# A change to a kernel

A Trainium2 kernel in raw Bass. Each change is traced through the code before it is run; then its result is given, and at the end why.

## The kernel

This version passes the check below.

~~~python
from contextlib import ExitStack
import numpy as np
import concourse.bass as bass
from concourse import mybir
F32 = mybir.dt.float32
F32R = mybir.dt.float32r
I32 = mybir.dt.int32
ALU = mybir.AluOpType
ACT = mybir.ActivationFunctionType
P = 128
FIELDS = 26
VECS = FIELDS + 1
SLOT = 32
PER_MM = P // SLOT
QS = P // PER_MM
TILES_PER_CHUNK = 2
FGROUP = 4
LOOKED_UP = [2, 3, 7, 9, 10, 18]
GROUPS = [[0, 4, 8, 12], [1, 6, 11, 16], [5, 13, 21], [14, 20, 26], [15, 17, 19], [22, 23, 24, 25]]
GATHERED = [f for group in GROUPS for f in group if f < FIELDS]
assert sorted(GATHERED + LOOKED_UP) == list(range(FIELDS))
BANK = 512
PAIRS = FIELDS * VECS // 2
OFFSET = [f * FIELDS - f * (f - 1) // 2 for f in range(FIELDS)]
GRAM_Q = 8
def dlrm_tower(nc, x, ids, lookup_ids, tables, w1, b1, w2, b2, w3, y):
    B, D = x.shape
    T = B // P
    CHUNKS = T // TILES_PER_CHUNK
    H1, H2 = w1.shape[1], w2.shape[1]
    M1, M2 = H1 // P, H2 // P
    NCOL = TILES_PER_CHUNK * P
    SQ = TILES_PER_CHUNK * QS
    PAIR_CHUNKS = [(c, min(P, PAIRS - c)) for c in range(0, PAIRS, P)]
    K1 = len(PAIR_CHUNKS) + 1
    ROWS = tables[LOOKED_UP[0]].shape[0]
    KT = -(-ROWS // P)
    KP = ROWS // KT
    assert all(tables[f].shape[0] == ROWS == KT * KP for f in LOOKED_UP)
    NL = len(LOOKED_UP)
    ONEHOTS = NL // 2
    assert NL == 2 * ONEHOTS
    x_v = x.rearrange("(p t) d -> p t d", t=T)
    ids_v = ids.rearrange("(p t) f -> p t f", t=T)
    y_v = y.rearrange("(p t) o -> p (t o)", t=T)
    with ExitStack() as ctx:
        def sb(name, shape, dt=F32):
            return ctx.enter_context(nc.sbuf_tensor(name, shape, dt))
        def ps(name, shape):
            return ctx.enter_context(nc.psum_tensor(name, shape, F32))
        def sem(name):
            return ctx.enter_context(nc.semaphore(name))
        idx = [sb(f"idx{s}", [P, FIELDS], I32) for s in range(2)]
        rows = [sb(f"rows{s}", [P, len(GATHERED) + 1, D]) for s in range(2)]
        place = {f: n for n, f in enumerate(GATHERED + [FIELDS])}
        vecs = sb("vecs", [P, TILES_PER_CHUNK, QS, PER_MM, SLOT])
        staged = [sb(f"staged{b}", [P, KT * D]) for b in range(2)]
        table_hi = sb("table_hi", [KP, NL, KT, D], F32R)
        table_lo = sb("table_lo", [KP, NL, KT, D], F32R)
        row_no_i = sb("row_no_i", [KP, KT], I32)
        row_no = sb("row_no", [KP, KT])
        ids_bc = [sb(f"ids_bc{h}", [KP, ONEHOTS, NCOL], I32) for h in range(2)]
        onehot = sb("onehot", [KP, ONEHOTS, KT, NCOL], F32R)
        gram = sb("gram", [P, FIELDS, TILES_PER_CHUNK, QS])
        inter = sb("inter", [SQ, PER_MM, PAIRS])
        pairs_hi = sb("pairs_hi", [P, len(PAIR_CHUNKS), NCOL], F32R)
        pairs_lo = sb("pairs_lo", [P, len(PAIR_CHUNKS), NCOL], F32R)
        dense_next = sb("dense_next", [P, NCOL])
        dense_hi = sb("dense_hi", [P, NCOL], F32R)
        dense_lo = sb("dense_lo", [P, NCOL], F32R)
        hid1 = [sb(f"hid1_{b}", [P, NCOL]) for b in range(2)]
        hid1_hi = sb("hid1_hi", [P, M1, NCOL], F32R)
        hid1_lo = sb("hid1_lo", [P, M1, NCOL], F32R)
        hid2 = sb("hid2", [P, M2, NCOL])
        w1_hi = sb("w1_hi", [P, K1, H1], F32R)
        w1_lo = sb("w1_lo", [P, K1, H1], F32R)
        w2_hi = sb("w2_hi", [P, M1, H2], F32R)
        w2_lo = sb("w2_lo", [P, M1, H2], F32R)
        w3_sb = sb("w3_sb", [P, M2])
        b1_sb = sb("b1_sb", [P, M1])
        b2_sb = sb("b2_sb", [P, M2])
        y_sb = sb("y_sb", [P, T])
        ident = sb("ident", [P, P])
        tr_ps = [ps(f"tr_ps{b}", [P, FGROUP, P]) for b in range(2)]
        gram_ps = [ps(f"gram_ps{b}", [P, 2, BANK]) for b in range(2)]
        tower_ps = [ps(f"tower_ps{b}", [P, BANK]) for b in range(2)]
        weights_loaded = sem("weights_loaded")
        staged_loaded = [sem(f"staged_loaded{b}") for b in range(2)]
        staged_hi = sem("staged_hi")
        staged_split = sem("staged_split")
        hi_ready = sem("hi_ready")
        hid1_split = sem("hid1_split")
        row_no_done = sem("row_no_done")
        row_no_ready = sem("row_no_ready")
        ids_bc_loaded = [sem(f"ids_bc_loaded{h}") for h in range(2)]
        onehot_ready = [sem(f"onehot_ready{n}") for n in range(ONEHOTS)]
        idx_loaded = [sem(f"idx_loaded{s}") for s in range(2)]
        rows_loaded = [[sem(f"rows_loaded{s}_{g}") for g in range(len(GROUPS))] for s in range(2)]
        dense_loaded = [sem(f"dense_loaded{s}") for s in range(2)]
        rows_free = [sem(f"rows_free{s}") for s in range(2)]
        ident_zeroed = sem("ident_zeroed")
        ident_ready = sem("ident_ready")
        pads_ready = sem("pads_ready")
        dense_ready = sem("dense_ready")
        tr_ready = sem("tr_ready")
        tr_evac = [sem(f"tr_evac{b}") for b in range(2)]
        gram_ready = sem("gram_ready")
        gram_evac = [sem(f"gram_evac{b}") for b in range(2)]
        tower_ready = sem("tower_ready")
        tower_evac = [sem(f"tower_evac{b}") for b in range(2)]
        y_stored = sem("y_stored")
        pool_gate = sem("pool_gate")
        pe_gate = sem("pe_gate")
        NG = len(GROUPS)
        TRS = NL + TILES_PER_CHUNK * NG
        DENSE_USE = NL + [FIELDS in group for group in GROUPS].index(True)
        assert NG % 2 == 0
        TR_USES = TRS // 2
        GR = QS // GRAM_Q
        GRS = TILES_PER_CHUNK * GR
        ZGROUPS = [list(range(f, min(f + FGROUP, FIELDS))) for f in range(0, FIELDS, FGROUP)]
        SPLITS = 1 + len(PAIR_CHUNKS)
        N_Z = len(ZGROUPS)
        rows_of = lambda s: [("rows", s, g) for g in range(NG)]
        grams_of = lambda s: [("gram", s, r) for r in range(GR)]
        samples = [("samples", n) for n in range(N_Z)]
        pairs = [("pairs", c) for c in range(len(PAIR_CHUNKS))]
        layer1s, layer2s = [("layer1", m) for m in range(M1)], [("layer2", m) for m in range(M2)]
        layer3s = [("layer3", s) for s in range(TILES_PER_CHUNK)]
        def between(a, b):
            out, used = [], 0
            for n, step in enumerate(a):
                out.append(step)
                until = len(b) * (n + 1) // len(a)
                out += b[used:until]
                used = until
            return out
        TOWER = samples + pairs + layer1s + layer2s + layer3s
        ROUND = (between(rows_of(0), samples) + between(grams_of(0), pairs) + between(rows_of(1), layer1s)
                 + between(grams_of(1), layer2s + layer3s))
        N_P = len(PAIR_CHUNKS)
        AT_P = N_Z
        AT_1 = AT_P + N_P
        AT_2 = AT_1 + M1
        AT_3 = AT_2 + M2
        USES = AT_3 + TILES_PER_CHUNK
        assert USES % 2 == 0 and TRS % 2 == 0 and GRS % 2 == 0
        def chunks_of_w1(c, n):
            return [(w1_hi[0:n, c, :], w1_lo[0:n, c, :], w1[c * P:c * P + n, :])]
        pair_rows = [chunks_of_w1(c, size)[0] for c, (at, size) in enumerate(PAIR_CHUNKS)]
        dense_rows = (w1_hi[:, K1 - 1, :], w1_lo[:, K1 - 1, :], w1[PAIRS:PAIRS + D, :])
        LOADS = [[(table_hi[:, n].rearrange("p k d -> p (k d)"), table_lo[:, n].rearrange("p k d -> p (k d)"),
                   tables[f].rearrange("(p k) d -> p (k d)", k=KT))] for n, f in enumerate(LOOKED_UP)]
        w1_parts = pair_rows + [dense_rows]
        LOADS += [w1_parts[c:c + 2] for c in range(0, K1, 2)]
        LOADS += [[(w2_hi[:, c, :], w2_lo[:, c, :], w2[c * P:(c + 1) * P, :]) for c in range(M1)]]
        def staged_at(load):
            at = 0
            for hi, lo, src in LOADS[load]:
                rows_, cols = src.shape
                yield staged[load % 2][0:rows_, at:at + cols], hi, lo, src
                at += cols
        def staged_count(load):
            return 16 * sum(len(LOADS[n]) for n in range(load % 2, load + 1, 2))
        def lookup_out(n):
            return tr_ps[n % 2][:, 0:TILES_PER_CHUNK, :]
        block = ctx.enter_context(nc.Block())
        @block.sync
        def _(sp):
            def load_ids_bc(h, chunk):
                sp.dma_start(ids_bc[h][:], lookup_ids[h * ONEHOTS:(h + 1) * ONEHOTS, bass.ds(chunk * NCOL, NCOL)]
                             .unsqueeze(0).to_broadcast([KP, ONEHOTS, NCOL])).then_inc(ids_bc_loaded[h], 16)
            def load_tiles(i):
                for s in range(TILES_PER_CHUNK):
                    sp.wait_ge(rows_free[s], i + 1)
                    t = bass.ds(i * TILES_PER_CHUNK + s, 1)
                    sp.dma_start(idx[s][:], ids_v[:, t, :].rearrange("p a f -> p (a f)")).then_inc(idx_loaded[s], 16)
                    sp.dma_start(rows[s][:, place[FIELDS], :],
                                 x_v[:, t, :].rearrange("p a d -> p (a d)")).then_inc(dense_loaded[s], 16)
            load_tiles(0)
            load_ids_bc(0, 0)
            for n in range(len(LOADS)):
                if n >= 2:
                    sp.wait_ge(staged_split, n - 1)
                for dst, _, _, src in staged_at(n):
                    sp.dma_start(dst, src).then_inc(staged_loaded[n % 2], 16)
                if n == 1:
                    load_ids_bc(1, 0)
            with sp.Fori(1, CHUNKS) as i:
                for h in range(2):
                    sp.wait_ge(onehot_ready[ONEHOTS - 1], 2 * i - 1 + h)
                    load_ids_bc(h, i)
                load_tiles(i)
            for b in range(2):
                sp.wait_ge(tower_evac[b], CHUNKS * USES // 2 + 1)
            sp.dma_start(y_v, y_sb[:]).then_inc(y_stored, 16)
            sp.wait_ge(y_stored, 16)
        @block.gpsimd
        def _(pool):
            pool.memset(ident[:], 0.0).then_inc(ident_zeroed, 1)
            pool.wait_ge(ident_zeroed, 1)
            pool.affine_select(out=ident[:], in_=ident[:], compare_op=ALU.not_equal, fill=1.0, base=0,
                               pattern=[[-1, P]], channel_multiplier=1).then_inc(ident_ready, 1)
            pool.iota(row_no_i[:], pattern=[[1, KT]], base=0, channel_multiplier=KT).then_inc(row_no_done, 1)
            for s in range(2):
                pool.memset(vecs[:, s, :, :, VECS:SLOT], 0.0).then_inc(pads_ready, 1)
            with pool.Fori(0, CHUNKS) as i:
                for s in range(TILES_PER_CHUNK):
                    pool.wait_ge(rows_free[s], i + 1)
                    pool.wait_ge(idx_loaded[s], 16 * i + 16)
                    pool.sem_inc(pool_gate)
                    for g, group in enumerate(GROUPS):
                        for f in group:
                            if f < FIELDS:
                                pool.indirect_dma_start(
                                    out=rows[s][:, place[f], :], out_offset=None, in_=tables[f][:, :],
                                    in_offset=bass.IndirectOffsetOnAxis(ap=idx[s][:, f:f + 1], axis=0),
                                ).then_inc(rows_loaded[s][g], 16)
        @block.tensor
        def _(pe):
            for s in range(2):
                pe.sem_inc(rows_free[s])
            pe.wait_ge(ident_ready, 1)
            def look_up(i, first=False):
                for n in range(NL):
                    pe.wait_ge(tr_evac[n % 2], TR_USES * i + n // 2 + 1)
                    pe.wait_ge(onehot_ready[n % ONEHOTS], 2 * i + n // ONEHOTS + 1)
                    if first:
                        pe.wait_ge(staged_split, n + 1)
                    products = [(part, k) for part in (table_hi, table_lo) for k in range(KT)]
                    for part, k in products:
                        last = nc.tensor.matmul(lookup_out(n), part[:, n, k, :], onehot[:, n % ONEHOTS, k, :],
                                                start=(part, k) == products[0], stop=(part, k) == products[-1])
                    last.then_inc(tr_ready, 1)
            def transpose_rows(i, s, g):
                group = GROUPS[g]
                n = NL + s * NG + g
                pe.wait_ge(rows_loaded[s][g], 16 * len([f for f in group if f < FIELDS]) * (i + 1))
                if FIELDS in group:
                    pe.wait_ge(dense_loaded[s], 16 * (i + 1))
                pe.wait_ge(tr_evac[n % 2], TR_USES * i + n // 2 + 1)
                for k, f in enumerate(group):
                    last = nc.tensor.transpose(tr_ps[n % 2][:, k, :], rows[s][:, place[f], :], ident[:])
                last.then_inc(tr_ready, 1)
            def gram_products(i, s, r):
                if r == 0:
                    for b in range(2):
                        pe.wait_ge(tr_evac[b], TR_USES * i + (NL + (s + 1) * NG + 1 - b) // 2 + 1)
                n = s * GR + r
                pe.wait_ge(gram_evac[n % 2], 2 * (GRS // 2 * i + n // 2 + 1))
                for k in range(GRAM_Q):
                    q = r * GRAM_Q + k
                    o = gram_ps[n % 2][:, k // 4, (k % 4) * PER_MM * FIELDS:(k % 4 + 1) * PER_MM * FIELDS]
                    last = nc.tensor.matmul(o, vecs[:, s, q, :, :].rearrange("p j f -> p (j f)"),
                                            vecs[:, s, q, :, 0:FIELDS], start=True, stop=True)
                    if q == 0:
                        last.then_inc(rows_free[s], 1)
                last.then_inc(gram_ready, 1)
            def tower_bank(i, n):
                pe.wait_ge(tower_evac[n % 2], USES // 2 * i + n // 2 + 1)
                return tower_ps[n % 2]
            def tower_evacuated(i, n):
                for b in range(2):
                    pe.wait_ge(tower_evac[b], USES // 2 * i + (n + 1 - b) // 2 + 1)
            def samples_up(i, n):
                if n == 0:
                    for b in range(2):
                        pe.wait_ge(gram_evac[b], 2 * (GRS // 2 * (i + 1) + 1))
                o = tower_bank(i, n)
                pe.sem_inc(pe_gate)
                for k, f in enumerate(ZGROUPS[n]):
                    last = nc.tensor.transpose(o[0:SQ, k * P:(k + 1) * P],
                                               gram[:, f, :, :].rearrange("p s q -> p (s q)"), ident[:])
                last.then_inc(tower_ready, 1)
            def pairs_up(i, c):
                if c == 0:
                    tower_evacuated(i, AT_P)
                at, size = PAIR_CHUNKS[c]
                o = tower_bank(i, AT_P + c)
                pe.sem_inc(pe_gate)
                for j in range(PER_MM):
                    last = nc.tensor.transpose(o[0:size, j * SQ:(j + 1) * SQ], inter[:, j, at:at + size],
                                               ident[0:SQ, 0:SQ])
                last.then_inc(tower_ready, 1)
            def products(out, terms):
                for n, (w, x) in enumerate(terms):
                    last = nc.tensor.matmul(out, w, x, start=n == 0, stop=n == len(terms) - 1)
                last.then_inc(tower_ready, 1)
            def layer1(i, m):
                if m == 0:
                    pe.wait_ge(dense_ready, i + 1)
                    tower_evacuated(i, AT_1)
                o = tower_bank(i, AT_1 + m)
                terms = []
                for c, (at, size) in enumerate(PAIR_CHUNKS + [(PAIRS, D)]):
                    w_hi, w_lo = (w[0:size, c, m * P:(m + 1) * P] for w in (w1_hi, w1_lo))
                    x_hi, x_lo = ((pairs_hi[0:size, c, :], pairs_lo[0:size, c, :]) if at < PAIRS
                                  else (dense_hi[:], dense_lo[:]))
                    terms += [(w_hi, x_hi), (w_hi, x_lo), (w_lo, x_hi)]
                products(o[:, 0:NCOL], terms)
            def layer2(i, m):
                if m == 0:
                    pe.wait_ge(hid1_split, M1 * (i + 1) + 2)
                o = tower_bank(i, AT_2 + m)
                terms = []
                for c in range(M1):
                    w_hi, w_lo = (w[:, c, m * P:(m + 1) * P] for w in (w2_hi, w2_lo))
                    terms += [(w_hi, hid1_hi[:, c, :]), (w_hi, hid1_lo[:, c, :]), (w_lo, hid1_hi[:, c, :])]
                products(o[:, 0:NCOL], terms)
            def layer3(i, s):
                if s == 0:
                    tower_evacuated(i, AT_3)
                o = tower_bank(i, AT_3 + s)
                for c in range(M2):
                    last = nc.tensor.matmul(o[:, 0:1], hid2[:, c, s * P:(s + 1) * P], w3_sb[:, c:c + 1],
                                            start=c == 0, stop=c == M2 - 1)
                last.then_inc(tower_ready, 1)
            def chunk(i, first=False, last=False):
                for stage, *at in ROUND:
                    if stage == "rows":
                        transpose_rows(i, *at)
                    elif stage == "gram":
                        gram_products(i, *at)
                    elif not first:
                        tower(i - 1, stage, *at)
                if not last:
                    look_up(i + 1)
            def tower(i, stage, n):
                {"samples": samples_up, "pairs": pairs_up, "layer1": layer1, "layer2": layer2,
                 "layer3": layer3}[stage](i, n)
            look_up(0, first=True)
            chunk(0, first=True)
            pe.wait_ge(staged_split, len(LOADS))
            pe.wait_ge(weights_loaded, 16 * 3)
            with pe.Fori(1, CHUNKS - 1) as i:
                chunk(i)
            chunk(CHUNKS - 1, last=True)
            for step in TOWER:
                tower(CHUNKS - 1, *step)
        def evacuate(eng, copy, relu, mine, quads, make_onehots=None, subtract=None):
            act_too = subtract is None
            assert act_too == (mine == DENSE_USE % 2)
            def split_load(load):
                parts = list(staged_at(load))
                if act_too:
                    eng.wait_ge(staged_loaded[load % 2], staged_count(load))
                    for whole, hi, lo, _ in parts:
                        last = copy(hi, whole)
                    last.then_inc(staged_hi, 1)
                else:
                    eng.wait_ge(staged_hi, load + 1)
                    for whole, hi, lo, _ in parts:
                        last = subtract(lo, whole, hi)
                    last.then_inc(staged_split, 1)
            def evac_lookups(i):
                for n in range(NL):
                    if n % 2 == mine:
                        eng.wait_ge(tr_ready, TRS * i + n + 1)
                        out = vecs[:, :, :, :, LOOKED_UP[n]].rearrange("p s q j -> p s j q")
                        src = lookup_out(n).rearrange("p s (j q) -> p s j q", j=PER_MM)
                        copy(out, src).then_inc(tr_evac[mine], 1)
                    if make_onehots and n < ONEHOTS:
                        eng.wait_ge(tr_ready, TRS * i + n + 1)
                        for k in range(KT):
                            make_onehots(i, 1, n, k)
            def evac_rows(i, s, g):
                group = GROUPS[g]
                n = NL + s * NG + g
                if n % 2 != mine:
                    return
                step = group[1] - group[0]
                eng.wait_ge(tr_ready, TRS * i + n + 1)
                out = vecs[:, s, :, :, group[0]:group[-1] + 1:step].rearrange("p q j f -> p f j q")
                src = tr_ps[mine][:, 0:len(group), :].rearrange("p f (j q) -> p f j q", j=PER_MM)
                if group[-1] == FIELDS:
                    copy(dense_next[:, s * P:(s + 1) * P], tr_ps[mine][:, len(group) - 1, :])
                copy(out, src).then_inc(tr_evac[mine], 1)
            def evac_gram(i, s, r):
                n = s * GR + r
                eng.wait_ge(gram_ready, GRS * i + n + 1)
                for j in quads:
                    quad = slice(j * SLOT, (j + 1) * SLOT)
                    src = gram_ps[n % 2][quad, :, 0:4 * PER_MM * FIELDS].rearrange(
                        "p b (k j f) -> p b k j f", k=4, j=PER_MM)[:, :, :, j, :]
                    out = gram[quad, :, s, r * GRAM_Q:(r + 1) * GRAM_Q].rearrange(
                        "p f (b k) -> p b k f", b=2)
                    last = copy(out, src)
                last.then_inc(gram_evac[n % 2], 1)
            def keep_dense(i):
                if act_too:
                    eng.wait_ge(tr_evac[mine], TR_USES * i + (NL + TILES_PER_CHUNK * NG + 1 - mine) // 2 + 1)
                    copy(dense_hi[:], dense_next[:]).then_inc(hi_ready, 1)
                else:
                    eng.wait_ge(hi_ready, SPLITS * i + 1)
                    subtract(dense_lo[:], dense_next[:], dense_hi[:]).then_inc(dense_ready, 1)
            def evac_tower(i, stage, at):
                n = {"samples": 0, "pairs": AT_P, "layer1": AT_1, "layer2": AT_2, "layer3": AT_3}[stage] + at
                o = tower_ps[n % 2]
                if stage == "pairs":
                    size = PAIR_CHUNKS[at][1]
                    src = o[0:size, 0:NCOL].rearrange("p (j s q) -> p j s q", j=PER_MM, s=TILES_PER_CHUNK)
                    hi, lo = (part[0:size, at, :].rearrange("p (s j q) -> p j s q", s=TILES_PER_CHUNK, j=PER_MM)
                              for part in (pairs_hi, pairs_lo))
                    if act_too:
                        eng.wait_ge(tower_ready, USES * i + n + 1)
                        copy(hi, src).then_inc(hi_ready, 1)
                    else:
                        eng.wait_ge(hi_ready, SPLITS * i + at + 2)
                        subtract(lo, src, hi).then_inc(tower_evac[n % 2], 1)
                    return
                if stage == "layer1":
                    bias = b1_sb[:, at:at + 1]
                    if act_too:
                        eng.wait_ge(tower_ready, USES * i + n + 1)
                        relu(hid1_hi[:, at, :], o[:, 0:NCOL], bias)
                        eng.wait_ge(hid1_split, M1 * i + at + 1)
                        relu(hid1[at % 2][:], o[:, 0:NCOL], bias).then_inc(tower_evac[n % 2], 1)
                    else:
                        eng.wait_ge(tower_evac[n % 2], USES // 2 * i + n // 2 + 2)
                        subtract(hid1_lo[:, at, :], hid1[at % 2][:], hid1_hi[:, at, :]).then_inc(hid1_split, 1)
                    return
                if n % 2 != mine:
                    return
                eng.wait_ge(tower_ready, USES * i + n + 1)
                if stage == "samples":
                    for k, f in enumerate(ZGROUPS[at]):
                        src = o[0:SQ, k * P:(k + 1) * P].rearrange("p (j f) -> p j f", j=PER_MM)
                        last = copy(inter[:, :, OFFSET[f]:OFFSET[f] + FIELDS - f], src[:, :, f + 1:VECS])
                elif stage == "layer2":
                    last = relu(hid2[:, at, :], o[:, 0:NCOL], b2_sb[:, at:at + 1])
                else:
                    last = copy(y_sb[:, bass.ds(i * TILES_PER_CHUNK + at, 1)], o[:, 0:1])
                last.then_inc(tower_evac[mine], 1)
            def chunk(i, first=False, last=False):
                if first:
                    eng.wait_ge(weights_loaded, 16 * 3)
                    for load in range(NL, len(LOADS)):
                        split_load(load)
                else:
                    keep_dense(i - 1)
                made = 0
                for at_step, (stage, *at) in enumerate(ROUND):
                    if stage == "rows":
                        evac_rows(i, *at)
                    elif stage == "gram":
                        evac_gram(i, *at)
                    elif not first:
                        evac_tower(i - 1, stage, *at)
                    if make_onehots and not last and at_step >= NG:
                        until = ONEHOTS * KT * (at_step + 1 - NG) // (len(ROUND) - NG)
                        for step in range(made, until):
                            make_onehots(i + 1, 0, step // KT, step % KT)
                        made = until
                if not last:
                    evac_lookups(i + 1)
            for evac in (tr_evac[mine], gram_evac[0], gram_evac[1], tower_evac[mine], hid1_split):
                eng.sem_inc(evac)
            for load in range(NL):
                split_load(load)
            evac_lookups(0)
            eng.wait_ge(pads_ready, 2)
            chunk(0, first=True)
            with eng.Fori(1, CHUNKS - 1) as i:
                chunk(i)
            chunk(CHUNKS - 1, last=True)
            keep_dense(CHUNKS - 1)
            for step in TOWER:
                evac_tower(CHUNKS - 1, *step)
        @block.vector
        def _(dve):
            def copy(o, a):
                return nc.vector.tensor_copy(o, a)
            def relu(o, a, bias):
                return nc.vector.tensor_scalar(o, a, bias, 0.0, ALU.add, ALU.max)
            dve.wait_ge(row_no_done, 1)
            nc.vector.tensor_copy(row_no[:], row_no_i[:]).then_inc(row_no_ready, 1)
            dve.wait_ge(row_no_ready, 1)
            def make_onehots(i, h, o, k):
                if o == 0 and k == 0:
                    dve.wait_ge(ids_bc_loaded[h], 16 * (i + 1))
                made = nc.vector.tensor_scalar(onehot[:, o, k, :], ids_bc[h][:, o, :], row_no[:, k:k + 1], None,
                                               ALU.is_equal)
                if k == KT - 1:
                    made.then_inc(onehot_ready[o], 1)
            for o in range(ONEHOTS):
                for k in range(KT):
                    make_onehots(0, 0, o, k)
            def subtract(o, a, b):
                return nc.vector.tensor_tensor(o, a, b.bitcast(F32), ALU.subtract)
            evacuate(dve, copy, relu, 0, [0], make_onehots, subtract)
        @block.scalar
        def _(act):
            with nc.allow_non_contiguous_dma(reason="biases and W_top3 one value per partition"):
                act.dma_start(w3_sb[:], w3.rearrange("(c p) o -> p (c o)", p=P)).then_inc(weights_loaded, 16)
                act.dma_start(b1_sb[:], b1.rearrange("(c p) -> p c", p=P)).then_inc(weights_loaded, 16)
                act.dma_start(b2_sb[:], b2.rearrange("(c p) -> p c", p=P)).then_inc(weights_loaded, 16)
            def copy(o, a):
                return nc.scalar.activation(o, a, ACT.Copy)
            def relu(o, a, bias):
                return nc.scalar.activation(o, a, ACT.Relu, bias=bias)
            evacuate(act, copy, relu, 1, [1, 2, 3])
def kernel(**inputs):
    import numpy as _np
    import concourse.bacc as _bacc
    from concourse import mybir as _mybir
    from concourse.bass_utils import run_bass_kernel_spmd as _run
    nc = _bacc.Bacc("TRN2", target_bir_lowering=False, num_devices=1)
    arrays, aps = {}, {}
    for name, a in inputs.items():
        a = _np.ascontiguousarray(a)
        arrays[f"in_{name}"] = a
        aps[name] = nc.dram_tensor(f"in_{name}", a.shape, _mybir.dt.from_np(a.dtype), kind="ExternalInput").ap()
    order = _np.ascontiguousarray(inputs["ids"]).reshape(P, -1, FIELDS)[:, :, LOOKED_UP].transpose(2, 1, 0)
    arrays["in_lookup_ids"] = _np.ascontiguousarray(order).reshape(len(LOOKED_UP), -1)
    lookup_ids = nc.dram_tensor("in_lookup_ids", arrays["in_lookup_ids"].shape, _mybir.dt.int32, kind="ExternalInput").ap()
    y = nc.dram_tensor("out_y", (inputs["ids"].shape[0], 1), _mybir.dt.float32, kind="ExternalOutput").ap()
    dlrm_tower(nc, aps["r_dense_x"], aps["ids"], lookup_ids, [aps[f"tbl_{f}"] for f in range(FIELDS)],
               aps["W_top1"], aps["b_top1"], aps["W_top2"], aps["b_top2"], aps["W_top3"], y)
    return _run(nc, [arrays], core_ids=[0]).results[0]["out_y"]
~~~

## The check

Each version is built for the chip and then run in the instruction-level simulator with its race detector on. The run must end, and the outputs must be finite and agree with the reference within bounds. A version can fail by a data race, a semaphore race, a deadlock, NaN or inf, wrong values, a read of memory that it has not written, or a refusal by the build. The simulator fills memory that was never written with NaN and refuses most reads of bytes that still belong to an earlier tile.

## Change 1, to the kernel above

~~~diff
--- before.py
+++ after.py
@@ -21,7 +21,8 @@
 assert sorted(GATHERED + LOOKED_UP) == list(range(FIELDS))
 BANK = 512
 PAIRS = FIELDS * VECS // 2
-OFFSET = [f * FIELDS - f * (f - 1) // 2 for f in range(FIELDS)]
+FIRST_PAIR = [f * (f - 1) // 2 for f in range(VECS)]
+GRAM_M = P - SLOT + FIELDS
 GRAM_Q = 8
 def dlrm_tower(nc, x, ids, lookup_ids, tables, w1, b1, w2, b2, w3, y):
     B, D = x.shape
@@ -62,7 +63,7 @@
         ids_bc = [sb(f"ids_bc{h}", [KP, ONEHOTS, NCOL], I32) for h in range(2)]
         onehot = sb("onehot", [KP, ONEHOTS, KT, NCOL], F32R)
         gram = sb("gram", [P, FIELDS, TILES_PER_CHUNK, QS])
-        inter = sb("inter", [SQ, PER_MM, PAIRS])
+        inter = sb("inter", [P, TILES_PER_CHUNK, FIRST_PAIR[-1] + SLOT])
         pairs_hi = sb("pairs_hi", [P, len(PAIR_CHUNKS), NCOL], F32R)
         pairs_lo = sb("pairs_lo", [P, len(PAIR_CHUNKS), NCOL], F32R)
         dense_next = sb("dense_next", [P, NCOL])
@@ -101,6 +102,7 @@
         ident_zeroed = sem("ident_zeroed")
         ident_ready = sem("ident_ready")
         pads_ready = sem("pads_ready")
+        samples_up = sem("samples_up")
         dense_ready = sem("dense_ready")
         tr_ready = sem("tr_ready")
         tr_evac = [sem(f"tr_evac{b}") for b in range(2)]
@@ -118,12 +120,10 @@
         TR_USES = TRS // 2
         GR = QS // GRAM_Q
         GRS = TILES_PER_CHUNK * GR
-        ZGROUPS = [list(range(f, min(f + FGROUP, FIELDS))) for f in range(0, FIELDS, FGROUP)]
         SPLITS = 1 + len(PAIR_CHUNKS)
-        N_Z = len(ZGROUPS)
         rows_of = lambda s: [("rows", s, g) for g in range(NG)]
         grams_of = lambda s: [("gram", s, r) for r in range(GR)]
-        samples = [("samples", n) for n in range(N_Z)]
+        samples = [("samples", f) for f in range(1, VECS)]
         pairs = [("pairs", c) for c in range(len(PAIR_CHUNKS))]
         layer1s, layer2s = [("layer1", m) for m in range(M1)], [("layer2", m) for m in range(M2)]
         layer3s = [("layer3", s) for s in range(TILES_PER_CHUNK)]
@@ -139,11 +139,11 @@
         ROUND = (between(rows_of(0), samples) + between(grams_of(0), pairs) + between(rows_of(1), layer1s)
                  + between(grams_of(1), layer2s + layer3s))
         N_P = len(PAIR_CHUNKS)
-        AT_P = N_Z
+        AT_P = 0
         AT_1 = AT_P + N_P
         AT_2 = AT_1 + M1
         AT_3 = AT_2 + M2
-        USES = AT_3 + TILES_PER_CHUNK
+        USES = AT_3 + 1
         assert USES % 2 == 0 and TRS % 2 == 0 and GRS % 2 == 0
         def chunks_of_w1(c, n):
             return [(w1_hi[0:n, c, :], w1_lo[0:n, c, :], w1[c * P:c * P + n, :])]
@@ -204,6 +204,8 @@
             pool.iota(row_no_i[:], pattern=[[1, KT]], base=0, channel_multiplier=KT).then_inc(row_no_done, 1)
             for s in range(2):
                 pool.memset(vecs[:, s, :, :, VECS:SLOT], 0.0).then_inc(pads_ready, 1)
+            pool.wait_ge(pads_ready, TILES_PER_CHUNK)
+            pool.memset(gram[P - SLOT:P, :, :, :], 0.0).then_inc(pads_ready, 1)
             with pool.Fori(0, CHUNKS) as i:
                 for s in range(TILES_PER_CHUNK):
                     pool.wait_ge(rows_free[s], i + 1)
@@ -250,9 +252,9 @@
                 pe.wait_ge(gram_evac[n % 2], 2 * (GRS // 2 * i + n // 2 + 1))
                 for k in range(GRAM_Q):
                     q = r * GRAM_Q + k
-                    o = gram_ps[n % 2][:, k // 4, (k % 4) * PER_MM * FIELDS:(k % 4 + 1) * PER_MM * FIELDS]
-                    last = nc.tensor.matmul(o, vecs[:, s, q, :, :].rearrange("p j f -> p (j f)"),
-                                            vecs[:, s, q, :, 0:FIELDS], start=True, stop=True)
+                    o = gram_ps[n % 2][0:GRAM_M, k // 4, (k % 4) * PER_MM * FIELDS:(k % 4 + 1) * PER_MM * FIELDS]
+                    last = nc.tensor.matmul(o, vecs[:, s, q, :, :].rearrange("p j f -> p (j f)")[:, 0:GRAM_M],
+                                            vecs[:, s, q, :, 1:VECS], start=True, stop=True)
                     if q == 0:
                         last.then_inc(rows_free[s], 1)
                 last.then_inc(gram_ready, 1)
@@ -262,25 +264,13 @@
             def tower_evacuated(i, n):
                 for b in range(2):
                     pe.wait_ge(tower_evac[b], USES // 2 * i + (n + 1 - b) // 2 + 1)
-            def samples_up(i, n):
-                if n == 0:
-                    for b in range(2):
-                        pe.wait_ge(gram_evac[b], 2 * (GRS // 2 * (i + 1) + 1))
-                o = tower_bank(i, n)
-                pe.sem_inc(pe_gate)
-                for k, f in enumerate(ZGROUPS[n]):
-                    last = nc.tensor.transpose(o[0:SQ, k * P:(k + 1) * P],
-                                               gram[:, f, :, :].rearrange("p s q -> p (s q)"), ident[:])
-                last.then_inc(tower_ready, 1)
             def pairs_up(i, c):
                 if c == 0:
-                    tower_evacuated(i, AT_P)
+                    pe.wait_ge(samples_up, i + 1)
                 at, size = PAIR_CHUNKS[c]
                 o = tower_bank(i, AT_P + c)
-                pe.sem_inc(pe_gate)
-                for j in range(PER_MM):
-                    last = nc.tensor.transpose(o[0:size, j * SQ:(j + 1) * SQ], inter[:, j, at:at + size],
-                                               ident[0:SQ, 0:SQ])
+                for s in range(TILES_PER_CHUNK):
+                    last = nc.tensor.transpose(o[0:size, s * P:(s + 1) * P], inter[:, s, at:at + size], ident[:])
                 last.then_inc(tower_ready, 1)
             def products(out, terms):
                 for n, (w, x) in enumerate(terms):
@@ -310,11 +300,12 @@
             def layer3(i, s):
                 if s == 0:
                     tower_evacuated(i, AT_3)
-                o = tower_bank(i, AT_3 + s)
+                o = tower_bank(i, AT_3)
                 for c in range(M2):
-                    last = nc.tensor.matmul(o[:, 0:1], hid2[:, c, s * P:(s + 1) * P], w3_sb[:, c:c + 1],
+                    last = nc.tensor.matmul(o[:, s:s + 1], hid2[:, c, s * P:(s + 1) * P], w3_sb[:, c:c + 1],
                                             start=c == 0, stop=c == M2 - 1)
-                last.then_inc(tower_ready, 1)
+                if s == TILES_PER_CHUNK - 1:
+                    last.then_inc(tower_ready, 1)
             def chunk(i, first=False, last=False):
                 for stage, *at in ROUND:
                     if stage == "rows":
@@ -326,8 +317,9 @@
                 if not last:
                     look_up(i + 1)
             def tower(i, stage, n):
-                {"samples": samples_up, "pairs": pairs_up, "layer1": layer1, "layer2": layer2,
-                 "layer3": layer3}[stage](i, n)
+                if stage in stages:
+                    stages[stage](i, n)
+            stages = {"pairs": pairs_up, "layer1": layer1, "layer2": layer2, "layer3": layer3}
             look_up(0, first=True)
             chunk(0, first=True)
             pe.wait_ge(staged_split, len(LOADS))
@@ -375,11 +367,13 @@
                 if group[-1] == FIELDS:
                     copy(dense_next[:, s * P:(s + 1) * P], tr_ps[mine][:, len(group) - 1, :])
                 copy(out, src).then_inc(tr_evac[mine], 1)
-            def evac_gram(i, s, r):
+            def evac_gram(i, s, r, first):
                 n = s * GR + r
                 eng.wait_ge(gram_ready, GRS * i + n + 1)
+                if s == 0 and r == 0 and act_too and not first:
+                    eng.wait_ge(samples_up, i)
                 for j in quads:
-                    quad = slice(j * SLOT, (j + 1) * SLOT)
+                    quad = slice(j * SLOT, min((j + 1) * SLOT, GRAM_M))
                     src = gram_ps[n % 2][quad, :, 0:4 * PER_MM * FIELDS].rearrange(
                         "p b (k j f) -> p b k j f", k=4, j=PER_MM)[:, :, :, j, :]
                     out = gram[quad, :, s, r * GRAM_Q:(r + 1) * GRAM_Q].rearrange(
@@ -394,13 +388,22 @@
                     eng.wait_ge(hi_ready, SPLITS * i + 1)
                     subtract(dense_lo[:], dense_next[:], dense_hi[:]).then_inc(dense_ready, 1)
             def evac_tower(i, stage, at):
-                n = {"samples": 0, "pairs": AT_P, "layer1": AT_1, "layer2": AT_2, "layer3": AT_3}[stage] + at
+                if stage == "samples":
+                    if not act_too:
+                        if at == 1:
+                            for b in range(2):
+                                eng.wait_ge(gram_evac[b], 2 * (GRS // 2 * (i + 1) + 1))
+                        last = nc.vector.transpose(
+                            inter[:, :, FIRST_PAIR[at]:FIRST_PAIR[at] + SLOT], gram[:, at - 1, :, :])
+                        if at == VECS - 1:
+                            last.then_inc(samples_up, 1)
+                    return
+                n = {"pairs": AT_P, "layer1": AT_1, "layer2": AT_2, "layer3": AT_3}[stage] + at
                 o = tower_ps[n % 2]
                 if stage == "pairs":
                     size = PAIR_CHUNKS[at][1]
-                    src = o[0:size, 0:NCOL].rearrange("p (j s q) -> p j s q", j=PER_MM, s=TILES_PER_CHUNK)
-                    hi, lo = (part[0:size, at, :].rearrange("p (s j q) -> p j s q", s=TILES_PER_CHUNK, j=PER_MM)
-                              for part in (pairs_hi, pairs_lo))
+                    src = o[0:size, 0:NCOL]
+                    hi, lo = (part[0:size, at, :] for part in (pairs_hi, pairs_lo))
                     if act_too:
                         eng.wait_ge(tower_ready, USES * i + n + 1)
                         copy(hi, src).then_inc(hi_ready, 1)
@@ -419,23 +422,21 @@
                         eng.wait_ge(tower_evac[n % 2], USES // 2 * i + n // 2 + 2)
                         subtract(hid1_lo[:, at, :], hid1[at % 2][:], hid1_hi[:, at, :]).then_inc(hid1_split, 1)
                     return
+                if stage == "layer3":
+                    n = AT_3
                 if n % 2 != mine:
                     return
-                eng.wait_ge(tower_ready, USES * i + n + 1)
-                if stage == "samples":
-                    for k, f in enumerate(ZGROUPS[at]):
-                        src = o[0:SQ, k * P:(k + 1) * P].rearrange("p (j f) -> p j f", j=PER_MM)
-                        last = copy(inter[:, :, OFFSET[f]:OFFSET[f] + FIELDS - f], src[:, :, f + 1:VECS])
-                elif stage == "layer2":
-                    last = relu(hid2[:, at, :], o[:, 0:NCOL], b2_sb[:, at:at + 1])
-                else:
-                    last = copy(y_sb[:, bass.ds(i * TILES_PER_CHUNK + at, 1)], o[:, 0:1])
-                last.then_inc(tower_evac[mine], 1)
+                if stage == "layer2":
+                    eng.wait_ge(tower_ready, USES * i + n + 1)
+                    relu(hid2[:, at, :], o[:, 0:NCOL], b2_sb[:, at:at + 1]).then_inc(tower_evac[mine], 1)
+                elif at == TILES_PER_CHUNK - 1:
+                    eng.wait_ge(tower_ready, USES * i + n + 1)
+                    copy(y_sb[:, bass.ds(i * TILES_PER_CHUNK, TILES_PER_CHUNK)],
+                         tower_ps[mine][:, 0:TILES_PER_CHUNK]).then_inc(tower_evac[mine], 1)
             def chunk(i, first=False, last=False):
                 if first:
                     eng.wait_ge(weights_loaded, 16 * 3)
-                    for load in range(NL, len(LOADS)):
-                        split_load(load)
+                    splits = iter(range(NL, len(LOADS)))
                 else:
                     keep_dense(i - 1)
                 made = 0
@@ -443,7 +444,9 @@
                     if stage == "rows":
                         evac_rows(i, *at)
                     elif stage == "gram":
-                        evac_gram(i, *at)
+                        evac_gram(i, *at, first)
+                        if first and (load := next(splits, None)) is not None:
+                            split_load(load)
                     elif not first:
                         evac_tower(i - 1, stage, *at)
                     if make_onehots and not last and at_step >= NG:
@@ -458,7 +461,7 @@
             for load in range(NL):
                 split_load(load)
             evac_lookups(0)
-            eng.wait_ge(pads_ready, 2)
+            eng.wait_ge(pads_ready, 3)
             chunk(0, first=True)
             with eng.Fori(1, CHUNKS - 1) as i:
                 chunk(i)
@@ -513,6 +516,10 @@
     order = _np.ascontiguousarray(inputs["ids"]).reshape(P, -1, FIELDS)[:, :, LOOKED_UP].transpose(2, 1, 0)
     arrays["in_lookup_ids"] = _np.ascontiguousarray(order).reshape(len(LOOKED_UP), -1)
     lookup_ids = nc.dram_tensor("in_lookup_ids", arrays["in_lookup_ids"].shape, _mybir.dt.int32, kind="ExternalInput").ap()
+    first_row = [a * FIELDS - a * (a - 1) // 2 for a in range(VECS)]
+    rows = [first_row[a] + f - a - 1 for f in range(VECS) for a in range(f)]
+    rows += range(PAIRS, PAIRS + P)
+    arrays["in_W_top1"] = _np.ascontiguousarray(inputs["W_top1"])[rows]
     y = nc.dram_tensor("out_y", (inputs["ids"].shape[0], 1), _mybir.dt.float32, kind="ExternalOutput").ap()
     dlrm_tower(nc, aps["r_dense_x"], aps["ids"], lookup_ids, [aps[f"tbl_{f}"] for f in range(FIELDS)],
                aps["W_top1"], aps["b_top1"], aps["W_top2"], aps["b_top2"], aps["W_top3"], y)
~~~

### Trace

1. Hunks in order.
   - Constants: `FIRST_PAIR` replaces `OFFSET`; `GRAM_M` = 128-32+26 = 122.
   - `inter` becomes [128, 2, 357].
   - New semaphore `samples_up`.
   - `ZGROUPS` and `N_Z` go. `samples` becomes 26 steps, f = 1..26.
   - `AT_P` = 0, `USES` = `AT_3` + 1.
   - Pool: a wait on `pads_ready`, then a memset of `gram[96:128]` as third increment.
   - PE gram: stationary cut to 122 columns, moving operand `1:VECS`.
   - PE samples stage removed. `pairs_up` waits on `samples_up` and makes two transposes. `layer3` shares one bank.
   - `evac_gram`: ACT waits on `samples_up`; the last quad ends at 122.
   - `evac_tower`: DVE transposes from `gram` to `inter`. The pair, layer2 and layer3 evacuations are rewritten.
   - `chunk(first)`: the splits of loads NL.. move from before the loop to after each gram step.
   - The pads wait becomes 3. The host permutes W_top1 rows.

2. Constants. PAIRS = 351, so `PAIR_CHUNKS` has sizes 128, 128, 95, with K1 = 4 and N_P = 3. `FIRST_PAIR[26]` = 325, and 325+32 = 357, exactly the width of `inter`. Old USES was 7+3+M1+M2+2 and new USES is 3+M1+M2+1; both need M1+M2 even, so the assert still holds.

3. Gram geometry. The output partition is 32j+a and the column is 26j'+(f-1). Quad 3 writes 96..121, that is a = 0..25. Partitions 122..127 of `gram` come from the pool memset. DVE and ACT both pass `eng.wait_ge(pads_ready, 3)` before their first gram write. In quads 0..2, rows 27..31 are products of zeroed pads. Nothing the transposes read is unwritten.

4. Does each transpose put the right pair in the right column? Per 32-partition quadrant and per s, input block [a, q] becomes [q, a], so `inter[32j+q, s, FIRST_PAIR[f]+a]` holds v_a·v_f. Step f spills junk for a ≥ f, starting at column FIRST_PAIR[f]+f = FIRST_PAIR[f+1], which step f+1 overwrites. This is a same-engine write-after-write. The Trainium skill's Vector page says the next op does not start until the pipe empties (output hazard), and its warning concerns reads after writes. The junk of f = 26 lies in 351..356, which nobody reads. How the detector treats the overlap is not shown. The host rows, in f-major order with a < f and index `first_row[a]+f-a-1`, match this layout. Sample order s, j, q matches `dense_next`.

5. Semaphores around `gram` and `inter`. GR = 4 and GRS = 8, so each bank gets 4 uses × 2 engines per chunk plus 2 initial increments. The DVE wait `2*(GRS//2*(i+1)+1)` = 8(i+1)+2 is exactly the total after chunk i. ACT's next gram writes wait for `samples_up` ≥ i, the count after tower i-1. DVE's own gram writes follow its transposes in its FIFO. For `inter` being overwritten, DVE has already waited on `hi_ready` for the third pair chunk of the earlier tower, which ACT raised after PE's `tower_ready`. Apart from DVE's own `gram` writes, which rest on its FIFO alone, these are ordered.

6. `layer3`. Both s use bank `AT_3 % 2`, in columns 0 and 1. The second group's start clears the bits over the bank, but the first group is already complete, so its data stays. One increment and one evacuation make one use, matching USES. `tower_bank` for s = 1 repeats a wait already met. The final SP wait `CHUNKS*USES//2+1` per bank still fits.

7. Moved splits: who needs `staged_split` early? Loads: 6 tables, then `w1_parts` of 4 entries taken two at a time gives 2, then one w2 load, so len(LOADS) = 9. SP runs `if n >= 2: sp.wait_ge(staged_split, n - 1)`:
   - n = 6 needs 5;
   - n = 7 needs 6;
   - n = 8 needs 7.

   Before `chunk(0, first=True)`, DVE runs `for load in range(NL): split_load(load)`, leaving `staged_split` = 6. SP therefore stops at n = 8 until load 6 is split.

8. Where is load 6 split now? Only after `evac_gram(i, *at, first)` in the ROUND loop. ROUND begins with `between(rows_of(0), samples)`, 6+26 = 32 entries, indices 0..31. The first gram step is at_step 32. In chunk 0 the samples steps do nothing, but each still advances `at_step`.

9. Does anything on DVE before at_step 32 need SP? The block `if make_onehots and not last and at_step >= NG` runs for every entry, first chunk included. Its bound is `until = 3*KT*(at_step - 5) // (len(ROUND) - 6)`. len(ROUND) = 32+4+3+6+M1+4+M2+2 = 51+M1+M2, so the divisor is 45+M1+M2. At at_step 31 the numerator is 78*KT. `staged` is KT*D wide and must hold two w1 parts, so with D = 128, KT ≥ 2*M1. It must also hold M1 parts of H2 columns, so KT ≥ M1*M2. With M1 = M2 = 1 that is 156 against 47. With M1 = 4, M2 = 2 it is at least 624 against 51. In every shape that fits, `until` ≥ 1 no later than at_step 31. The exact H1, H2 and ROWS are not printed, but the inequality does not need them.

10. That first call is `make_onehots(1, 0, 0, 0)`, with o = 0 and k = 0, so it executes `dve.wait_ge(ids_bc_loaded[h], 16 * (i + 1))`, that is `ids_bc_loaded[0]` ≥ 32. By then SP has issued only `load_ids_bc(0, 0)`, worth 16. The second load on h = 0 is in SP's Fori at i = 1, behind the whole LOADS loop.

11. Closing the circle:
    - DVE waits for `ids_bc_loaded[0]` = 32;
    - SP must first pass n = 8, which needs `staged_split` = 7;
    - the only increment of `staged_split` is in DVE's `subtract` branch of `split_load`;
    - split 6 is later in DVE's own stream, at at_step 32.

    ACT cannot help, since it increments only `staged_hi`. CHUNKS is at least 2, so chunk 0 is not `last`. Before the change the three splits ran ahead of the loop, which let SP finish LOADS.

12. Remaining places. Dropping `pe.sem_inc(pe_gate)` leaves that semaphore unused, with no waiter. fp32 on the DVE transpose: the Trainium skill gives 32×32 blocks and no dtype limit, and the shapes [128, 2, 32] agree on both sides. PE reads weights only after `staged_split` reaches 9, in program order after chunk 0, which is correct had it been reached.

13. Weighing. The cycle between DVE and SP in chunk 0 is fixed by program order and holds on every schedule. It also comes before any tower work, so the overlapping transposes are never reached. A build refusal of the transpose is the only thing that could precede it, and nothing printed supports one. The forecast is a hang in the first chunk.

Verdict before the run: it deadlocks (chance of passing: 4 in 100).

### Result

The version deadlocked.

~~~text
DeadlockException: Deadlock detected!
simulate(): machine quiescent with 35 timeline(s) still parked — deadlock:
  core 0 I-1521: parked on SemWait { wait: SyncWait { sync_type: semaphore, id: 109, ant_name: Some("ids_bc_loaded0"), wait_mode: sem_ge_imm, wait_value: Some(32), wait_reg: None }, receive_overhead_ns: 7 }
  core 0 I-1990: parked on SemWait { wait: SyncWait { sync_type: semaphore, id: 137, ant_name: Some("tr_ready"), wait_mode: sem_ge_imm, wait_value: Some(12), wait_reg: None }, receive_overhead_ns: 8 }
[cut]
~~~

## Trying a fix

Steps 8 to 11 found it: I-1521, waiting for `ids_bc_loaded0` at 32, is step 10's wait; I-1990 at `tr_ready` 12 is likely downstream. Split 6 must precede that wait; splitting after `rows` steps supplies this inside chunk 0, leaving the one-hot schedule alone.

~~~diff
--- before.py
+++ after.py
@@ -444,8 +444,8 @@
                     if stage == "rows":
                         evac_rows(i, *at)
+                        if first and (load := next(splits, None)) is not None:
+                            split_load(load)
                     elif stage == "gram":
                         evac_gram(i, *at, first)
-                        if first and (load := next(splits, None)) is not None:
-                            split_load(load)
                     elif not first:
                         evac_tower(i - 1, stage, *at)
~~~

Split 6 now follows the row step at index 0, before the loop's `make_onehots` calls, which come no earlier than index 6, so SP passes n = 8 and reaches the second `load_ids_bc(0, ...)`. Splits 7 and 8 follow indices 5 and 10, in the same order on both engines, so no new cycle appears. The hidden risk is the tower: overlapping DVE transposes into `inter` have no wait between them, and the race detector has not yet seen them. Chance of passing: 79 in 100.

The patched version failed with a data race.

~~~text
RaceCondition: Single-core race (core 0)
WRITE(inter) without proper synchronization with prior op WRITE(inter) which is DVE instruction #134, but this WRITE is only synchronized with DVE instructions through #131.
Prior Instruction I-1643 : DVE StreamTranspose wait:S[gram_evac1]>=R[DVE_tmp_1639] out=[dt.float32@inter_set:[[714, 128], [357, 2], [1, 32]]] in=[dt.float32@gram_set:[[1664, 128], [1, 64]]] 
Current Instruction I-1644 : DVE StreamTranspose out=[dt.float32@inter_set+1:[[714, 128], [357, 2], [1, 32]]] in=[dt.float32@gram_set+64:[[1664, 128], [1, 64]]] 
~~~

### A second try, on top of the first

The deadlock is gone and a fault it hid now shows. I-1643 writes 32 columns of `inter` from 0; I-1644, from 1, shares 31 of them, yet is synchronized only through DVE #131, not #134. `FIRST_PAIR` advances by f, at most 25 between steps, below `SLOT` = 32, so every neighbouring pair overlaps, and only f = 26 increments `samples_up`. Program order, step 4's ground, does not supply the ordering the detector demands. The repair makes every transpose increment `samples_up` and each later one wait for its predecessor, so the final values always win. The PE and ACT waits scale to 26 per chunk. DVE's first gram write of a chunk overwrites `gram` that its own transposes read, likewise without a wait, so that wait now covers DVE too.

~~~diff
--- before.py
+++ after.py
@@ -267,5 +267,5 @@
             def pairs_up(i, c):
                 if c == 0:
-                    pe.wait_ge(samples_up, i + 1)
+                    pe.wait_ge(samples_up, (VECS - 1) * (i + 1))
                 at, size = PAIR_CHUNKS[c]
                 o = tower_bank(i, AT_P + c)
@@ -371,6 +371,6 @@
                 n = s * GR + r
                 eng.wait_ge(gram_ready, GRS * i + n + 1)
-                if s == 0 and r == 0 and act_too and not first:
-                    eng.wait_ge(samples_up, i)
+                if s == 0 and r == 0 and not first:
+                    eng.wait_ge(samples_up, (VECS - 1) * i)
                 for j in quads:
                     quad = slice(j * SLOT, min((j + 1) * SLOT, GRAM_M))
@@ -394,8 +394,9 @@
                             for b in range(2):
                                 eng.wait_ge(gram_evac[b], 2 * (GRS // 2 * (i + 1) + 1))
+                        else:
+                            eng.wait_ge(samples_up, (VECS - 1) * i + at - 1)
                         last = nc.vector.transpose(
                             inter[:, :, FIRST_PAIR[at]:FIRST_PAIR[at] + SLOT], gram[:, at - 1, :, :])
-                        if at == VECS - 1:
-                            last.then_inc(samples_up, 1)
+                        last.then_inc(samples_up, 1)
                     return
                 n = {"pairs": AT_P, "layer1": AT_1, "layer2": AT_2, "layer3": AT_3}[stage] + at
~~~

Steps 2 to 26 each wait for the increment just before them, and step 1 of a later chunk follows the previous last write through PE, ACT and `hi_ready`. Counts reach exactly 26 per chunk, and no later increment can precede an ACT or PE wait that excludes it. The new risks are a miscounted wait and register use by the added expressions in the loop; values in the tower remain unproven but trace correctly. Chance of passing: 86 in 100.

The patched version passed the check.

The pass bears out both causes: no deadlock and no race remain, and the outputs agree, though the patched version was not run on a chip. The waits between transposes cure the reported race. The wait added before DVE's `gram` writes was not run alone, so its need is not proven. Given up: splits after gram steps, and transposes of one chunk issued without completion waits.

## Why change 1 failed

The first rule comes from the code: a semaphore wait whose increment, directly or through another queue, needs work that lies behind the waiter in its own stream is never met. A chip would hang too. In the passing kernel `split_load` for the last three loads ran before the loop, so SP could finish LOADS.

The second rule comes from the detector: two DVE writes to the same bytes need the completion of the earlier one waited for, directly or through a chain of waits, or an explicit drain between them, since DVE program order alone is not counted. The rule is not one for every engine: the accumulating matmuls of TensorE in this kernel write the same bytes with no wait between them and pass. Before the change the copies into `inter` were exactly `FIELDS - f` wide and disjoint, so no two of one chunk had to be ordered against each other.

The trace in hindsight. The forecast of a hang was right; steps 7 to 11 decided it. Step 9 put the stop no later than index 31 by a bound over unprinted shapes. Step 4 rested the overlapping transposes on the next op waiting for the pipe to empty and left the detector's view open; the detector refused them once the deadlock was gone. The Trainium skill's Vector page also says that a next op which is not held starts earlier.

The fp32 DVE transpose was already past the build when the deadlock was reported. The pass of the patched version settles that the host row order and pair layout agree. It does not settle step 5's reliance on DVE's FIFO for its own `gram` writes, because the patched version adds a wait there; without that wait, it was not run. Before the change PE read `gram` ahead of the next gram products, so `gram_ready` covered that order.

To carry over. When work that frees a staging slot is moved later in an engine's stream, check every wait that engine now meets first, and whether the DMA queue that must satisfy it is itself behind a load needing that slot. When DVE writes begin to overlap, order each after the completion of the earlier ones it overlaps, by a wait, a chain of waits or an explicit drain.
